# A change to a kernel

A Trainium2 kernel in raw Bass for eight cores. Each change is traced through the code before it is run; then its result is given, and at the end why.

## The inputs

From the reference program:

~~~python
kernel_name = 'mk_macaron_d1_jaxref_r4_f9b17d'
~~~

The reference program's inputs, by name, type and shape, before any split over the cores:

~~~text
L0_attn_x: float32 [4, 512, 512]
L0_attn_Wq: float32 [2048, 512]
L0_attn_Wk: float32 [2048, 512]
L0_attn_Wv: float32 [2048, 512]
L0_attn_Wa: float32 [2048, 512]
L0_attn_ba: float32 [2048]
L0_attn_Wb: float32 [16, 512]
L0_attn_bb: float32 [16]
L0_attn_qconv_w: float32 [2048, 4]
L0_attn_qconv_b: float32 [2048]
L0_attn_kconv_w: float32 [2048, 4]
L0_attn_kconv_b: float32 [2048]
L0_attn_vconv_w: float32 [2048, 4]
L0_attn_vconv_b: float32 [2048]
L0_attn_Wg: float32 [2048, 512]
L0_attn_Wo: float32 [512, 2048]
L0_attn_ln_w: float32 [128]
L0_attn_ln_b: float32 [128]
L0_ffn_lut: float32 [16]
L0_ffn_gate_idx: int32 [1376, 512]
L0_ffn_up_idx: int32 [1376, 512]
L0_ffn_down_idx: int32 [512, 1376]
~~~

## The kernel

This version passes the check below. Parts that the changes do not touch are left out, as marked.

~~~python
from contextlib import ExitStack
import concourse.bass as bass
from concourse import mybir
F32 = mybir.dt.float32
F32R = mybir.dt.float32r
BF16 = mybir.dt.bfloat16
I32 = mybir.dt.int32
U8 = mybir.dt.uint8
U16 = mybir.dt.uint16
ALU = mybir.AluOpType
ACT = mybir.ActivationFunctionType
CORES = 8
P = 128
B, T, HID = 4, 512, 512
H, D, K = 16, 128, 4
N = H
INTER, LUT = 1376, 16
KH = HID // P
OT = (INTER + P - 1) // P
# ... lines 20 to 22 left out
TL = T * B // CORES
TO = TL // P
SUP, BLK = 32, 8
NB = SUP // BLK
NSUP = T // SUP
QSUP = (T - TL) // SUP
def rows(o):
    return P if o < OT - 1 else OLAST
GU_AT = [2 * KH * P * o for o in range(OT)]
GU = sum(2 * KH * rows(o) for o in range(OT))
WD = OT * HID
def mid(ap, axis, n):
    a = ap.unsqueeze(axis)
    shape = list(a.shape)
    shape[axis] = n
    return a.broadcast_to(shape)
def after(eng, sem, n):
    if n > 0:
        eng.wait_ge(sem, n)
# ... lines 42 to 44 left out
    def sb(self, name, shape, dt=F32):
        return self.ctx.enter_context(self.nc.sbuf_tensor(f"{self.tag}_{name}", shape, dt))
    def ps(self, name, n=1, shape=(P, 512), dt=F32):
        t = [self.ctx.enter_context(self.nc.psum_tensor(f"{self.tag}_{name}{j}", list(shape), dt)) for j in range(n)]
        return t if n > 1 else t[0]
    def sem(self, name):
        return self.ctx.enter_context(self.nc.semaphore(f"{self.tag}_{name}"))
    def sems(self, name, n):
        return [self.sem(f"{name}{j}") for j in range(n)]
# ... lines 54 to 76 left out
        s_ = Space(nc, ctx, "f1")
# ... lines 78 to 315 left out
MATS = "kvqag"
BACK = K // 2 * 2
def projections(nc, xt, ident, w, w_in, x1, live, k_d, v_d, a_d, q_d, g_d, b_d, gk_d, gq_d, W, cw_d, ba, Wb, bb):
    with ExitStack() as ctx:
        s_ = Space(nc, ctx, "pr")
        HC = 4
# ... lines 322 to 331 left out
        be = s_.sb("be", [H, 2, T])
# ... lines 333 to 335 left out
        kq = [s_.sb(f"kq{j}", [P, NSUP + QSUP, HC, SUP]) for j in range(2)]
        res = {m: [s_.sb(f"{m}{j}", [P, sup[m], HC, SUP]) for j in range(2)] for m in "vag"}
        res["k"], res["q"] = [t[:, 0:NSUP] for t in kq], [t[:, NSUP:] for t in kq]
        FT, QT, BT = T // P, TL // P, P // BLK
# ... lines 340 to 344 left out
        dst = dict(zip("kvqag", (k_d, v_d, q_d, a_d, g_d)))
# ... lines 346 to 354 left out
        b_out, x_out = s_.sem("b_out"), s_.sem("x_out")
# ... lines 356 to 363 left out
        UNITS = [(h, m) for h in range(H) for m in MATS]
# ... lines 365 to 442 left out
            def gram(h):
                pe.wait_ge(kc_done, h + 1)
                pe.wait_ge(silu_done, conv_no(M * h + MATS.index("q")) + 1)
                after(pe, gram_cut, 2 * h)
                kqh = kq[h // HC % 2][:, :, h % HC, :]
                for f in range(FT):
                    own = kc[h % 2][:, f * P:(f + 1) * P]
                    if f < FT - QT:
                        last = pe.matmul(tp[0][:, f * P:(f + 1) * P], own, own, start=True, stop=True)
                    else:
                        both = kqh.rearrange("p (i c) t -> p i c t", c=QSUP)[:, 1:3, 4 * (f - QT):4 * (f - QT) + 4, :]
                        bank = tp[0][:, QT * P:] if f == FT - QT else tp[1][:, 0:QT * P]
                        last = pe.matmul(bank, own, both, start=True, stop=True)
                last.then_inc(gram_mm, 1)
# ... lines 457 to 483 left out
        def _(act):
# ... lines 485 to 504 left out
            for n, (h, m) in enumerate(UNITS):
# ... lines 506 to 508 left out
                lo, hi = cols(m)
# ... lines 510 to 536 left out
        def _(dve):
# ... lines 538 to 553 left out
            def cut(h):
# ... lines 555 to 560 left out
                dve.tensor_tensor(gm[:, FT:, :], tp[1][:, 0:QT * P].rearrange("p (f t) -> p f t", t=P), mid(own, 1, QT), ALU.mult).then_inc(gram_cut, 1)
            def blocks_of(h):
                dve.wait_ge(gram_cut, 2 * h + 2)
                for out, chunks in ((gk[:, 0:FT - QT + 1, h, :], gm[:, 0:FT - QT + 1, :]), (gk[:, FT - 1:, h, :], gm[:, FT:FT + 1, :]),
                                    (gq[:, :, h, :], gm[:, FT - 1::QT, :])):
                    ins = dve.tensor_reduce(out, chunks.rearrange("p f (b t) -> p f t b", t=BLK), mybir.AxisListType.X, ALU.add)
                ins.then_inc(gram_done, 1)
            for n, (h, m) in enumerate(UNITS):
# ... lines 569 to 575 left out
                i, lo, hi = MATS.index(m), *cols(m)
# ... lines 577 to 580 left out
                for j in range(1, K):
                    if j > 1:
                        dve.wait_ge(taps, (K - 2) * c + j - 1)
                    ins = dve.scalar_tensor_tensor(yt[:, j:wdt], p[:, 0:wdt - j], cw[:, h, i, K - 1 - j:K - j], yt[:, j:wdt],
                                                   ALU.mult, ALU.add)
                    ins.then_inc(taps if j < K - 1 else conv_done, 1)
# ... lines 587 to 592 left out
            dve.tensor_tensor(gk[:, :, :, :], gk[:, :, :, :], mid(nbT[:, :, :], 3, BLK), ALU.mult).then_inc(g_scaled, 1)
def scan(nc, k_d, v_d, a_d, q_d, b_d, gk_d, gq_d, o, al_d):
    with ExitStack() as ctx:
        s_ = Space(nc, ctx, "sc")
        GR = 2
        HG = N // GR
        HEADS = [slice(g * HG, (g + 1) * HG) for g in range(GR)]
        TILE = P // SUP
# ... lines 601 to 620 stand in the diff
        WF = two("WF", [P, HG, SUP])
        wS = two("wS", [CB, D])
        wF = two("wF", [P, TG, D])
        X = [s_.sb(f"X{g}", [CB, NB - 1, 2, HG * (SUP - BLK)]) for g in range(GR)]
        kx = s_.sb("kx", [P, NB, N, BLK])
        XF = [s_.sb(f"XF{g}", [P, TG, 2, TILE * SUP]) for g in range(GR)]
        kS = two("kS", [P, GR * TG, D])
        S = two("S", [P, HG, D])
# ... lines 629 to 639 stand in the diff
        pT = s_.ps("pT")
# ... lines 641 to 652 stand in the diff
        s_dec, s_sum, os_done = (sems(x, GR) for x in ("s_dec", "s_sum", "os_done"))
        om_done, o_step = sem("om_done"), sem("o_step")
        block = ctx.enter_context(nc.Block())
        def is_q(c):
            return c >= QSUP
# ... lines 658 to 667 stand in the diff
        XALL = XS + GR
        ROWS = TILE
        WFS = 2
        LAST = NSUP - 1
        al_no = lambda c: GR + (2 * GR + 1) * c
        kt_no = lambda c, g: g if c == 0 else al_no(c - 1) + 1 + g
        wf_no = lambda c, g: al_no(c) + 1 + GR + g
        def x_no(c, p):
# ... lines 676 to 695 stand in the diff
            return pC[g][:, 0:w].rearrange("p (i n t) -> p i n t", i=1 + is_q(c), n=HG)
        def incoming(g, c, j):
            return pc(g, c, j - 1) if j else pc(g, c - 1, NB - 1)
# ... lines 699 to 710 stand in the diff
            return [(of, i, r_) for i, r_ in UPDATES.get(p, ()) if 0 <= of < LAST - 1]
        def keys(eng, c):
            u = c % 2
            eng.wait_ge(in_done[u], loads(c))
            if c >= 2:
                eng.wait_ge(x_mm, x_no(c - 2, XS - 1) + 1)
                if c >= 3:
                    eng.wait_ge(x_mm, xf_no(c - 3, GR - 1) + 1)
# ... lines 719 to 754 stand in the diff
                if c < LAST - 1:
                    sp.wait_ge(t_out, al_no(c) + 1)
                    sp.dma_start(al_d[c], aT[:, :]).then_inc(al_st, 16)
                    sp.wait_ge(al_st, 16 * (c + 1))
# ... lines 759 to 780 stand in the diff
            pool.wait_ge(cleared, CLEARED)
            def decays(c):
                u = c % 2
                if c >= 2:
                    for g in range(GR):
                        pool.wait_ge(wf_done[g], WFS * (c - 1))
                        pool.wait_ge(zf[g], NB * (c - 1))
# ... lines 788 to 822 stand in the diff
                for lo, hi in ((0, NB),) if c < LAST else ((0, NB - 1), (NB - 1, NB)):
# ... lines 824 to 830 stand in the diff
                            ins.then_inc(om_done, 1)
            def state_decay(c, g):
                pool.wait_ge(al_ld, 16 * (c + 1))
                pool.wait_ge(z_mm[g], c + 1)
# ... lines 835 to 867 stand in the diff
                    rows_ = src.shape[1]
                    last = pe.transpose(pT[0:rows_, i * D:(i + 1) * D], src, ident[:, :])
                last.then_inc(t_mm, 1)
            def tiles(t, first):
                return [t[:, first + TILE * i:first + TILE * (i + 1), :].rearrange("p n t -> p (n t)") for i in range(TG)]
            def k_tiles(c, g):
                pe.wait_ge(in_done[c % 2], loads(c))
                turn(kt_no(c, g), tiles(k[c % 2], g * HG))
            def decay_rows(c):
                pe.wait_ge(dp_step, DP * (c + 1))
                turn(al_no(c), [suf[c % 2][:, 0, :]])
            def cross(c, j, g):
                u, rem = c % 2, SUP - (j + 1) * BLK
                if j == 0 and g == 0:
                    pe.wait_ge(kx_done, c + 1)
# ... lines 883 to 890 stand in the diff
                last.then_inc(x_mm, 1)
            def cross_super(c, g):
                Q = 1 + is_q(c + 1)
                after(pe, x_out, xf_no(c, g))
                for t in range(TG):
                    hs = slice(g * HG + t * TILE, g * HG + (t + 1) * TILE)
                    for i in range(Q):
                        at = (t * Q + i) * P
                        last = pe.matmul(pX[:, at:at + P], k[c % 2][:, hs, :].rearrange("p n t -> p (n t)"),
                                         kbq[(c + 1) % 2][:, i, hs, :], start=True, stop=True)
                last.then_inc(x_mm, 1)
            def z_start(c, g):
                u = c % 2
                pe.wait_ge(kb_done, c + 1)
                pe.wait_ge(in_done[u], loads(c))
# ... lines 906 to 912 left out
            def turn_w(c, g, j):
# ... lines 914 to 916 left out
                if is_q(c):
                    pe.wait_ge(os_done[g], NB * nq(c) + j + 1)
                    pe.wait_ge(r_out[g], NB * nq(c) + j + 1)
                pe.transpose(pC[g][0:CB, 0:D], W[g][:, j, :, :].rearrange("p n t -> p (n t)"), ident[:, :]).then_inc(w_mm[g], 1)
            def correct(c, g, j):
                pe.wait_ge(x_out, x_no(c, GR * j + g) + 1)
# ... lines 923 to 926 left out
            def correct_super(c, g):
                Q = 1 + is_q(c + 1)
                pe.wait_ge(wf_done[g], WFS * (c + 1))
                turn(wf_no(c, g), tiles(WF[g], 0))
                if is_q(c):
                    pe.wait_ge(os_done[g], NB * nq(c + 1))
                    pe.wait_ge(r_out[g], NB * nq(c + 1))
                pe.wait_ge(x_out, xf_no(c, g) + 1)
                pe.wait_ge(t_out, wf_no(c, g) + 1)
                for t in range(TG):
                    last = pe.matmul(pc(g, c, NB - 1)[:, :, t * TILE:(t + 1) * TILE, :], wF[g][:, t, :], XF[g][:, t, 0:Q, :],
                                     start=True, stop=True)
                last.then_inc(c_mm[g], 1)
            def update(c, g, i):
# ... lines 941 to 947 stand in the diff
                    pe.wait_ge(s_sum[g], ROWS * c + i - 1)
                at = slice(SUP * i, SUP * (i + 1))
                pe.wait_ge(s_dec[g], c + 1)
                pe.matmul(u_bank(g, i), ident[:, :], S[g][:, i::TILE, :], start=True, stop=False)
                for t in range(TG):
                    last = pe.matmul(u_bank(g, i)[:, t * D:(t + 1) * D], kS[c % 2][at, g * TG + t, :], wF[g][at, t, :],
                                     start=False, stop=(t == TG - 1))
                last.then_inc(u_mm[g], 1)
            def stay_busy(n):
                for _ in range(n):
                    pe.matmul(pW[:, :], busy[:, 0:P], busy[:, :], start=True, stop=True)
            pe.wait_ge(consts, CONSTS)
            pe.wait_ge(cleared, CLEARED)
# ... lines 961 to 968 stand in the diff
            for c in range(NSUP):
# ... lines 970 to 976 stand in the diff
                        correct_super(c, g)
                    if j < NB - 1 and more:
# ... lines 979 to 988 stand in the diff
                        update(*u)
                    if more and p in (3, 5):
                        z_start(c + 1, p // 4)
                    if more and p in (4, 5):
                        k_tiles(c + 1, p - 4)
                    if more and p in (1, 3):
                        cross_super(c, p // 2)
# ... lines 996 to 1011 stand in the diff
            def copy_k(c, g):
                after(act, u_mm[g], ROWS * (c - 1))
                turn(kt_no(c, g), kS[c % 2][:, g * TG:(g + 1) * TG, :].rearrange("p t d -> p (t d)"))
            def copy_decays(c):
                after(act, al_st, 16 * c)
                turn(al_no(c), aT[:, :], 1, N)
            def order_k(c):
                act.wait_ge(in_done[c % 2], loads(c))
                if c:
                    act.wait_ge(x_mm, x_no(c - 1, XS - 1) + 1)
                act.activation(kx[:, :, :, :], blocks(k[c % 2][:, :, :]), ACT.Copy).then_inc(kx_done, 1)
            def masked(dst, src, mask_, ins_of):
                for n in range(mask_.shape[1]):
                    ins = act.activation(dst[..., n, :], src[..., n, :], ACT.Copy, scale=mask_[:, n:n + 1])
                ins.then_inc(ins_of, 1)
            def x_mask(c, j, g):
                Q, rem = 1 + is_q(c), SUP - (j + 1) * BLK
                w = Q * HG * rem
                act.wait_ge(x_mm, x_no(c, GR * j + g) + 1)
# ... lines 1031 to 1033 left out
            def xf_mask(c, g):
                Q = 1 + is_q(c + 1)
                act.wait_ge(x_mm, xf_no(c, g) + 1)
# ... lines 1037 to 1039 left out
            def copy_state(c, g, i):
                act.wait_ge(u_mm[g], ROWS * c + i + 1)
                act.activation(S[g][:, i::TILE, :], u_bank(g, i).rearrange("p (t d) -> p t d", d=D), ACT.Copy).then_inc(s_sum[g], 1)
            act.wait_ge(consts, CONSTS)
            act.wait_ge(cleared, CLEARED)
# ... lines 1045 to 1052 stand in the diff
                more = c < LAST
                if more:
                    order_k(c + 1)
                for p in range(XALL if more else XS):
                    j, g = p // GR, p % GR
                    if j < NB - 1:
                        act.wait_ge(w_mm[g], (NB - 1) * c + j + 1)
                        after(act, c_mm[g], NB * c + j)
                        act.activation(wS[g][:, :], pC[g][0:CB, 0:D], ACT.Copy).then_inc(w_out[g], 1)
                    else:
                        after(act, u_mm[g], ROWS * c)
# ... lines 1064 to 1071 stand in the diff
                        copy_state(*u)
                    if more and p in (4, 5):
# ... lines 1074 to 1094 stand in the diff
                    m = NB * c + j
                    dve.wait_ge(c_mm[g], m)
                    dve.wait_ge(zf[g], m)
                    dve.tensor_tensor(zc, zt[g][:, 0:1 + Q, :, j * BLK:], zc, ALU.add).then_inc(z_add[g], 1)
# ... lines 1099 to 1126 stand in the diff
                if j == NB - 1 and c == LAST:
                    return
                if j < NB - 1:
                    after(dve, w_mm[g], (NB - 1) * (c - 1) + j + 1)
                    after(dve, wf_done[g], WFS * c)
                    dve.tensor_tensor(W[g][:, j, :, :], dec, src, ALU.mult).then_inc(w_done[g], 1)
                else:
                    dve.tensor_tensor(WF[g][:, :, j * BLK:], dec, src, ALU.mult).then_inc(wf_done[g], 1)
# ... lines 1135 to 1141 stand in the diff
                else:
                    dve.memset(zn, 0.0).then_inc(zf[g], 1)
            def carry_super(c, g):
                Q = is_q(c + 1)
                A = mid(mid(suf[c % 2][:, 0, HEADS[g]], 2, SUP), 1, 1 + Q)
                dve.wait_ge(z_mm[g], c + 1)
                dve.wait_ge(z_add[g], NB * c + NB - 1)
                dve.tensor_tensor(zt[g][:, 0:1 + Q, :, :], zbank(g)[:, 0:1 + Q], A, ALU.mult).then_inc(zf[g], 1)
            def to_end(c, g):
                dve.wait_ge(w_done[g], (NB - 1) * (c + 1))
                after(dve, t_mm, wf_no(c - 1, g) + 1 if c else 0)
                dst = WF[g][:, :, 0:SUP - BLK].rearrange("p n (j s) -> p j n s", s=BLK)
                dve.tensor_tensor(dst, W[g][:, :, :, :], mid(suf[c % 2][:, 1:NB, HEADS[g]], 3, BLK), ALU.mult).then_inc(wf_done[g], 1)
            def o_add(c, s):
                u = c % 2
                ov = blocks(o[:, nq(c), :, :])[:, :, :, s:]
                if s == 0:
                    for g in range(GR):
# ... lines 1160 to 1190 stand in the diff
            for c in range(NSUP):
                more = c < LAST
                work = spare(c)
                def between(*key):
                    for fn, args in work.get(key, ()):
# ... lines 1196 to 1227 stand in the diff
    with ExitStack() as ctx:
        s_ = Space(nc, ctx, "ou")
        C = TL // SUP
# ... lines 1231 to 1237 left out
        COLS = N * SUP // P
# ... lines 1239 to 1261 left out
        sem = s_.sem
        ln_in = sem("ln_in")
        g_in, w_in, gu_in, wd_in, x_in = (sem(n) for n in ("g_in", "w_in", "gu_in", "wd_in", "x_in"))
        consts_done, m_done, c_done, sq_done, v_done = (sem(n) for n in ("consts_done", "m_done", "c_done", "sq_done", "v_done"))
        e_done, r_done, rb_done, n_done, a_done, og_done = (sem(n) for n in ("e_done", "r_done", "rb_done", "n_done", "a_done", "og_done"))
# ... lines 1267 to 1273 left out
        def _(sp):
# ... lines 1275 to 1286 left out
        def _(pool):
# ... lines 1288 to 1300 left out
        def _(pe):
# ... lines 1302 to 1307 left out
            def var(c):
                pe.wait_ge(sq_done, c + 1)
                for i in range(COLS):
                    at = c * COLS + i
# ... lines 1312 to 1314 left out
            def spread(c):
                pe.wait_ge(r_done, 1 + c // (C // 2))
                after(pe, n_done, c - 1)
                for i in range(COLS):
                    at = c * COLS + i
# ... lines 1320 to 1349 left out
            for a in range(OT):
                m = rows(a)
                after(pe, h_done, a - 1)
                for mat, (bank, s) in enumerate(((pm, gate_done), (pv, up_done))):
                    for k in range(KH):
                        at = GU_AT[a] + (mat * KH + k) * m
# ... lines 1356 to 1434 left out
        return nc.dram_tensor(name, tuple(shape), F32, kind="Internal").ap()
    gu_d, wd_d, x1 = scratch("gu_d", [P, GU]), scratch("wd_d", [P, WD]), scratch("x1_d", [TL, HID])
    k_d, v_d, a_d = (scratch(n, [P, NSUP, N, SUP]) for n in ("k_d", "v_d", "a_d"))
    q_d, g_d = (scratch(n, [P, NSUP - QSUP, N, SUP]) for n in ("q_d", "g_d"))
    b_d, al_d = scratch("b_d", [NSUP, 2, N, SUP]), scratch("al_d", [NSUP, N, D])
    gk_d, gq_d = scratch("gk_d", [NSUP, NB, BLK, N, BLK]), scratch("gq_d", [NSUP - QSUP, NB, BLK, N, BLK])
    with ExitStack() as ctx:
        s_ = Space(nc, ctx, "ab")
# ... lines 1443 to 1481 left out
~~~

## The check

Each version is built for the chip and then run in the instruction-level simulator with its race detector on. The run must end, and the outputs must be finite and agree with the reference within bounds. A version can fail by a data race, a semaphore race, a deadlock, NaN or inf, wrong values, a read of memory that it has not written, or a refusal by the build. The simulator fills memory that was never written with NaN and refuses most reads of bytes that still belong to an earlier tile.

## Change 1, to the kernel above

~~~diff
--- before.py
+++ after.py
@@ -601,20 +601,22 @@
         TG = HG // TILE
         CB = HG * BLK
         two = lambda name, shape: [s_.sb(f"{name}{u}", shape) for u in range(2)]
-        k, v, a = (two(x, [P, N, SUP]) for x in "kva")
+        k, a = (two(x, [P, N, SUP]) for x in "ka")
         b = two("b", [P, 2, N, SUP])
         kbq = two("kbq", [P, 2, N, SUP])
         r = two("r", [P, N, SUP])
-        Dp = two("Dp", [P, NB, N, BLK + 1, BLK + 1])
+        Dp = s_.sb("Dp", [P, NB, N, BLK, BLK + 1])
+        D0 = two("D0", [P, NB, N, BLK + 1])
+        DE = two("DE", [P, NB, N, BLK])
         suf = two("suf", [P, NB + 1, N])
-        KROW = [N * sum(BLK - 1 - i for i in range(s)) for s in range(BLK)]
-        QROW = [N * sum(BLK - i for i in range(s)) for s in range(BLK + 1)]
-        KP, QP = KROW[BLK - 1], QROW[BLK]
-        kk = s_.sb("kk", [P, NB, KP])
-        G = two("G", [P, NB, KP])
-        kq = s_.sb("kq", [P, NB, QP])
-        Gq = two("Gq", [P, NB, QP])
-        tmp = two("tmp", [P, HG, BLK])
+        HB = BLK // 2
+        Gr = s_.sb("Gr", [P, BLK - 1, NB, N, BLK])
+        KN = two("KN", [P, 2, NB, N, HB, HB])
+        KF = two("KF", [P, NB, N, HB, HB])
+        pq = s_.sb("pq", [P, 2 * NB * N, 3])
+        Gq = two("Gq", [P, NB, BLK, N, BLK])
+        tmp = two("tmp", [P, HG, HB, HB])
+        red = two("red", [P, HG, HB])
         z0 = s_.sb("z0", [P, HG, BLK])
         zt = two("zt", [P, 2, HG, SUP])
         W = two("W", [P, NB - 1, HG, BLK])
@@ -629,11 +631,10 @@
         aT = s_.sb("aT", [N, D])
         Ab = s_.sb("Ab", [P, N, D])
         ident = s_.sb("ident", [P, P])
-        ones = s_.sb("ones", [P, P])
         busy = s_.sb("busy", [P, 512], BF16)
         mask = s_.sb("mask", [CB, HG])
         mask_t = s_.sb("mask_t", [P, TILE])
-        pG = s_.ps("pG")
+        pU = s_.ps("pU")
         pZ = s_.ps("pZ", GR)
         pC = s_.ps("pC", GR)
         pX = s_.ps("pX")
@@ -641,12 +642,14 @@
         pW = s_.ps("pW")
         sem, sems = s_.sem, s_.sems
         consts, cleared = sem("consts"), sem("cleared")
-        CONSTS, CLEARED = 9, 8
-        in_done = sems("in_done", 2)
-        kb_done, r_done, kk_done, dp_step, kq_done = (sem(x) for x in ("kb_done", "r_done", "kk_done", "dp_step", "kq_done"))
-        G_mm, G_out, x_mm, x_out, kx_done = (sem(x) for x in ("G_mm", "G_out", "x_mm", "x_out", "kx_done"))
+        CONSTS, CLEARED = 8, 13
+        in_done, v_in, gq_in = sems("in_done", 2), sems("v_in", 2), sems("gq_in", 2)
+        g_in = sem("g_in")
+        kb_done, r_done, dp_step, de_done = (sem(x) for x in ("kb_done", "r_done", "dp_step", "de_done"))
+        f_done, n_step = sem("f_done"), sem("n_step")
+        x_mm, x_out, kx_done = (sem(x) for x in ("x_mm", "x_out", "kx_done"))
         t_mm, t_out, al_st, al_ld = (sem(x) for x in ("t_mm", "t_out", "al_st", "al_ld"))
-        dg_done, dq_done = sem("dg_done"), sem("dq_done")
+        dq_done = sem("dq_done")
         z_mm, w_mm, w_out, c_mm, u_mm = (sems(x, GR) for x in ("z_mm", "w_mm", "w_out", "c_mm", "u_mm"))
         chain, w_done, wf_done, zf, z_add = (sems(x, GR) for x in ("chain", "w_done", "wf_done", "zf", "z_add"))
         r_out = sems("r_out", GR)
@@ -658,10 +661,10 @@
         def nq(c):
             return max(0, c - QSUP)
         def loads(c):
-            return 16 * sum(5 if is_q(i) else 4 for i in range(c % 2, c + 1, 2))
+            return 16 * sum(4 if is_q(i) else 3 for i in range(c % 2, c + 1, 2))
         def blocks(ap):
             return ap.rearrange("p n (j t) -> p j n t", j=NB)
-        CH = 2 * BLK
+        CH = 9
         CHAIN = NB * CH
         DP = BLK + NB
         XS = GR * (NB - 1)
@@ -676,20 +679,6 @@
             return p if c == 0 else XS + XALL * (c - 1) + p + min(p // 2, GR)
         def xf_no(c, g):
             return x_no(c + 1, 2 * g + 1) + 1
-        K_AT, Q_AT = {1: 0, 2: 1, 4: 2, 5: 3}, {0: 0, 1: 1, 2: 2, 3: 3, 4: 4}
-        def grams(c, p):
-            qs = [("q", c, Q_AT[p])] if p in Q_AT and is_q(c) else []
-            ks = [("k", c + 1, K_AT[p])] if p in K_AT and c < LAST else []
-            return qs + ks
-        GRAMS = [("k", 0, j) for j in range(NB)] + [m for c in range(NSUP) for p in range(XALL if c < LAST else XS) for m in grams(c, p)]
-        G_NO = {m: i for i, m in enumerate(GRAMS)}
-        def gram_bank(m):
-            kind, c, i = m
-            if kind == "k":
-                return kk[:, i, :], G[c % 2][:, i, :], pG[:, 0:KP]
-            if i == 0:
-                return kq[:, :, 0:QROW[1]], Gq[c % 2][:, :, 0:QROW[1]], pG[:, :].rearrange("p (j x) -> p j x", j=NB)
-            return kq[:, i - 1, QROW[1]:], Gq[c % 2][:, i - 1, QROW[1]:], pG[:, 0:QP - QROW[1]]
         def pc(g, c, j):
             c, rem = (c, SUP - (j + 1) * BLK) if j < NB - 1 else (c + 1, SUP)
             w = (1 + is_q(c)) * HG * rem
@@ -699,12 +688,12 @@
         def solved(g, c, j):
             return incoming(g, c, j)[:, 0, :, 0:BLK]
         def u_bank(g, i):
-            bank = (pX if i % 2 else pZ[0]) if g == 0 else pZ[1 - i % 2]
+            bank = (pU if i % 2 else pZ[0]) if g == 0 else pZ[1 - i % 2]
             return bank[:, 0:TG * D]
         def zbank(g):
             return pZ[g][:, :].rearrange("p (i n t) -> p i n t", i=2, t=SUP)
         FILL_START, FILL_CROSS = 8, 3
-        FILLS, FILLQ = (4, 4, 4, 4, 4, 4, 2, 8), (2, 1, 0, 0, 0, 0, 2, 6)
+        FILLS, FILLQ = (4, 4, 4, 4, 4, 4, 2, 8), (3, 3, 3, 3, 3, 3, 2, 6)
         UPDATES = {6: ((0, 0), (0, 1), (0, 2)), 7: ((0, 3), (1, 0)), 0: ((1, 1),), 1: ((1, 2),), 2: ((1, 3),)}
         def updates(c, p):
             of = c if p >= XS else c - 1
@@ -719,36 +708,45 @@
                 for g in range(GR):
                     after(eng, z_mm[g], c - 2)
             eng.tensor_tensor(kbq[u][:, 0, :, :], k[u][:, :, :], b[u][:, 1, :, :], ALU.mult).then_inc(kb_done, 1)
-            eng.wait_ge(kb_done, c + 1)
-            if c:
-                eng.wait_ge(G_mm, G_NO["k", c - 1, NB - 1] + 1)
-            kv, kbv = blocks(k[u][:, :, :]), blocks(kbq[u][:, 0, :, :])
-            for s in range(BLK - 1):
-                m = BLK - 1 - s
-                ins = eng.tensor_tensor(kk[:, :, KROW[s]:KROW[s + 1]].rearrange("p j (n t) -> p j n t", n=N),
-                                         kbv[:, :, :, s + 1:], kv[:, :, :, s:s + 1].broadcast_to([P, NB, N, m]), ALU.mult)
-            ins.then_inc(kk_done, 1)
         @block.sync
         def _(sp):
             def load(c):
                 u = c % 2
                 if c >= 2:
-                    sp.wait_ge(kk_done, c - 1)
+                    sp.wait_ge(kb_done, c - 1)
                     sp.wait_ge(dp_step, DP * (c - 1))
                     sp.wait_ge(r_done, c - 1)
                     sp.wait_ge(kx_done, c - 1)
                     sp.wait_ge(x_mm, xf_no(c - 2, GR - 1) + 1)
                     sp.wait_ge(t_mm, kt_no(c - 2, GR - 1) + 1)
                     if is_q(c - 2):
-                        sp.wait_ge(kq_done, nq(c - 1))
                         for g in range(GR):
                             sp.wait_ge(z_mm[g], c - 1)
-                for dst, src in ((k, k_d), (a, a_d), (v, v_d)):
+                for dst, src in ((k, k_d), (a, a_d)):
                     sp.dma_start(dst[u][:, :, :], src[:, c]).then_inc(in_done[u], 16)
                 sp.dma_start(b[u][:, :, :, :], b_d[c:c + 1].broadcast_to([P, 2, N, SUP])).then_inc(in_done[u], 16)
                 if is_q(c):
                     sp.dma_start(kbq[u][:, 1, :, :], q_d[:, c - QSUP]).then_inc(in_done[u], 16)
+            def load_grams(c):
+                after(sp, f_done, c)
+                after(sp, n_step, 12 * (c - 1) + 6)
+                for j in range(NB):
+                    src = gk_d[c:c + 1, j, 1:].rearrange("c t n s -> c t (n s)").broadcast_to([P, BLK - 1, N * BLK])
+                    sp.dma_start(Gr[:, :, j, :, :].rearrange("p t n s -> p t (n s)"), src).then_inc(g_in, 16)
+            def load_values(c):
+                u = c % 2
+                if c >= 2:
+                    for g in range(GR):
+                        sp.wait_ge(chain[g], CHAIN * (c - 1))
+                    after(sp, om_done, BLK * nq(c - 1))
+                sp.dma_start(r[u][:, :, :], v_d[:, c]).then_inc(v_in[u], 16)
+            def load_queries(c):
+                u = c % 2
+                after(sp, o_step, BLK * nq(c - 1))
+                sp.dma_start(Gq[u][:, :, :, :, :], gq_d[c - QSUP:c - QSUP + 1].broadcast_to([P, NB, BLK, N, BLK])).then_inc(gq_in[u], 16)
             load(0)
+            load_values(0)
+            load_grams(0)
             for c in range(NSUP):
                 if c < LAST:
                     load(c + 1)
@@ -759,22 +757,26 @@
                     for g in range(GR):
                         after(sp, s_dec[g], c)
                     sp.dma_start(Ab[:, :, :], al_d[c:c + 1].broadcast_to([P, N, D])).then_inc(al_ld, 16)
+                if c < LAST:
+                    load_grams(c + 1)
+                    load_values(c + 1)
+                    if is_q(c + 1):
+                        load_queries(c + 1)
         @block.gpsimd
         def _(pool):
             identity_step(pool, ident, consts)
-            pool.memset(ones[:, :], 1.0).then_inc(consts, 1)
             pool.memset(mask[:, :], 1.0).then_inc(consts, 1)
-            pool.wait_ge(consts, 4)
+            pool.wait_ge(consts, 3)
             pool.affine_select(out=mask[:, :], in_=mask[:, :], compare_op=ALU.is_ge, fill=0.0, base=0,
                                pattern=[[-BLK, HG]], channel_multiplier=1).then_inc(consts, 1)
-            pool.wait_ge(consts, 5)
+            pool.wait_ge(consts, 4)
             pool.affine_select(out=mask[:, :], in_=mask[:, :], compare_op=ALU.is_ge, fill=0.0, base=BLK - 1,
                                pattern=[[BLK, HG]], channel_multiplier=-1).then_inc(consts, 1)
             pool.memset(mask_t[:, :], 1.0).then_inc(consts, 1)
-            pool.wait_ge(consts, 7)
+            pool.wait_ge(consts, 6)
             pool.affine_select(out=mask_t[:, :], in_=mask_t[:, :], compare_op=ALU.is_ge, fill=0.0, base=0,
                                pattern=[[-SUP, TILE]], channel_multiplier=1).then_inc(consts, 1)
-            pool.wait_ge(consts, 8)
+            pool.wait_ge(consts, 7)
             pool.affine_select(out=mask_t[:, :], in_=mask_t[:, :], compare_op=ALU.is_ge, fill=0.0, base=SUP - 1,
                                pattern=[[SUP, TILE]], channel_multiplier=-1).then_inc(consts, 1)
             pool.wait_ge(consts, CONSTS)
@@ -788,35 +790,56 @@
                         if is_q(c - 2):
                             pool.wait_ge(os_done[g], NB * nq(c - 1))
                     pool.wait_ge(t_mm, al_no(c - 2) + 1)
+                after(pool, de_done, c)
                 pool.wait_ge(in_done[u], loads(c))
                 n = DP * c
                 for s in range(BLK, 0, -1):
                     av = blocks(a[u][:, :, :])[:, :, :, s - 1:s]
                     after(pool, dp_step, n if s < BLK else 0)
-                    pool.tensor_tensor(Dp[u][:, :, :, s - 1, s:], Dp[u][:, :, :, s, s:],
-                                       av.broadcast_to([P, NB, N, BLK + 1 - s]), ALU.mult).then_inc(dp_step, 1)
+                    dst = Dp[:, :, :, s - 2, s:] if s > 1 else D0[u][:, :, :, 1:]
+                    pool.tensor_tensor(dst, Dp[:, :, :, s - 1, s:], av.broadcast_to([P, NB, N, BLK + 1 - s]), ALU.mult).then_inc(dp_step, 1)
                     n += 1
-                pool.tensor_tensor(r[u][:, :, :], v[u][:, :, :], b[u][:, 0, :, :], ALU.mult).then_inc(r_done, 1)
                 for j in range(NB - 1, -1, -1):
                     pool.wait_ge(dp_step, n)
-                    pool.tensor_tensor(suf[u][:, j, :], suf[u][:, j + 1, :], Dp[u][:, j, :, 0, BLK], ALU.mult).then_inc(dp_step, 1)
+                    pool.tensor_tensor(suf[u][:, j, :], suf[u][:, j + 1, :], D0[u][:, j, :, BLK], ALU.mult).then_inc(dp_step, 1)
                     n += 1
-            def queries(c):
+                pool.wait_ge(v_in[u], 16 * (c // 2 + 1))
+                pool.tensor_tensor(r[u][:, :, :], r[u][:, :, :], b[u][:, 0, :, :], ALU.mult).then_inc(r_done, 1)
+            def solve_rows(c):
                 u = c % 2
-                if nq(c):
-                    pool.wait_ge(G_mm, G_NO["q", c - 1, NB] + 1)
-                for s in range(BLK):
-                    m = BLK - s
-                    ins = pool.tensor_tensor(kq[:, :, QROW[s]:QROW[s + 1]].rearrange("p j (n t) -> p j n t", n=N),
-                                             blocks(kbq[u][:, 1, :, :])[:, :, :, s:],
-                                             blocks(k[u][:, :, :])[:, :, :, s:s + 1].broadcast_to([P, NB, N, m]), ALU.mult)
-                ins.then_inc(kq_done, 1)
+                pool.wait_ge(g_in, 16 * NB * (c + 1))
+                pool.wait_ge(dp_step, DP * (c + 1))
+                if c >= 2:
+                    for g in range(GR):
+                        pool.wait_ge(chain[g], CHAIN * (c - 1))
+                n = 12 * c
+                dec = Dp[:, :, :, :, :].rearrange("p j n s t -> p (j n) s t")
+                gram = Gr[:, :, :, :, :].rearrange("p t j n s -> p t (j n) s")
+                for h in range(2):
+                    kn = KN[u][:, h, :, :, :, :].rearrange("p j n t s -> p (j n) t s")
+                    for t in range(1, HB):
+                        at = HB * h + t
+                        pool.tensor_tensor(kn[:, :, t, 0:t], gram[:, at - 1, :, HB * h:at], dec[:, :, HB * h:at, at], ALU.mult).then_inc(n_step, 1)
+                pool.tensor_tensor(KF[u][:, :, :, :, :].rearrange("p j n t s -> p (j n) t s"),
+                                   gram[:, HB - 1:, :, 0:HB].rearrange("p t n s -> p n t s"),
+                                   dec[:, :, 0:HB, HB:BLK].rearrange("p n s t -> p n t s"), ALU.mult).then_inc(f_done, 1)
+                f = KN[u][:, :, :, :, :, :].rearrange("p h j n t s -> p (h j n) (t s)")
+                pool.wait_ge(n_step, n + 6)
+                pool.tensor_tensor(pq[:, :, 0:2], f[:, :, 9:15:5], f[:, :, 4:10:5], ALU.mult).then_inc(n_step, 1)
+                pool.tensor_tensor(pq[:, :, 2:3], f[:, :, 14:15], f[:, :, 8:9], ALU.mult).then_inc(n_step, 1)
+                pool.wait_ge(n_step, n + 8)
+                pool.tensor_tensor(f[:, :, 8:14:5], f[:, :, 8:14:5], pq[:, :, 0:2], ALU.add).then_inc(n_step, 1)
+                pool.tensor_tensor(f[:, :, 12:13], f[:, :, 12:13], pq[:, :, 2:3], ALU.add).then_inc(n_step, 1)
+                pool.wait_ge(n_step, n + 10)
+                pool.tensor_tensor(pq[:, :, 2:3], f[:, :, 13:14], f[:, :, 4:5], ALU.mult).then_inc(n_step, 1)
+                pool.wait_ge(n_step, n + 11)
+                pool.tensor_tensor(f[:, :, 12:13], f[:, :, 12:13], pq[:, :, 2:3], ALU.add).then_inc(n_step, 1)
             def q_pairs(c):
                 u = c % 2
-                pool.wait_ge(G_out, G_NO["q", c, NB] + 1)
+                pool.wait_ge(gq_in[u], 16 * (nq(c) // 2 + 1))
                 for s in range(BLK):
-                    f = Gq[u][:, :, QROW[s]:QROW[s + 1]].rearrange("p j (n t) -> p j n t", n=N)
-                    pool.tensor_tensor(f, f, Dp[u][:, :, :, s + 1, s + 1:], ALU.mult).then_inc(dq_done, 1)
+                    f = Gq[u][:, :, s, :, s:]
+                    pool.tensor_tensor(f, f, Dp[:, :, :, s, s + 1:], ALU.mult).then_inc(dq_done, 1)
             def o_mult(c):
                 u = c % 2
                 pool.wait_ge(dq_done, BLK * nq(c + 1))
@@ -824,7 +847,7 @@
                     for g in range(GR):
                         pool.wait_ge(r_out[g], NB * nq(c) + hi)
                     for s in range(BLK):
-                        f = Gq[u][:, lo:hi, QROW[s]:QROW[s + 1]].rearrange("p j (n t) -> p j n t", n=N)
+                        f = Gq[u][:, lo:hi, s, :, s:]
                         e = blocks(r[u][:, :, :])[:, lo:hi, :, s:s + 1]
                         ins = pool.tensor_tensor(f, f, e.broadcast_to([P, hi - lo, N, BLK - s]), ALU.mult)
                         if hi == NB:
@@ -835,33 +858,24 @@
                 after(pool, s_sum[g], ROWS * c)
                 pool.tensor_tensor(S[g][:, :, :], S[g][:, :, :], Ab[:, HEADS[g], :], ALU.mult).then_inc(s_dec[g], 1)
             decays(0)
-            pool.wait_ge(kk_done, 1)
+            solve_rows(0)
             keys(pool, 1)
             for c in range(NSUP):
                 if c and is_q(c - 1):
-                    q_pairs(c - 1)
                     o_mult(c - 1)
                 if c < LAST:
                     decays(c + 1)
+                    solve_rows(c + 1)
                 if c < LAST - 1:
                     state_decay(c, 0)
+                    state_decay(c, 1)
                 if c < LAST and is_q(c + 1):
-                    queries(c + 1)
-                if c < LAST - 1:
-                    state_decay(c, 1)
+                    q_pairs(c + 1)
                 if c + 2 < NSUP:
                     keys(pool, c + 2)
-            q_pairs(LAST)
             o_mult(LAST)
         @block.tensor
         def _(pe):
-            def gram(m):
-                kind, c, i = m
-                if i == 0:
-                    pe.wait_ge(kk_done if kind == "k" else kq_done, c + 1 if kind == "k" else nq(c) + 1)
-                src, _, bank = gram_bank(m)
-                after(pe, G_out, G_NO[m])
-                pe.matmul(bank, ones[:, :], src, start=True, stop=True).then_inc(G_mm, 1)
             def turn(no, srcs):
                 after(pe, t_out, no)
                 for i, src in enumerate(srcs):
@@ -883,8 +897,6 @@
                     pe.wait_ge(kb_done, c + 1)
                     pe.wait_ge(in_done[u], loads(c))
                 after(pe, x_out, x_no(c, GR * j + g))
-                if j == 0 and g == 0 and c >= 2:
-                    pe.wait_ge(s_sum[0], ROWS * (c - 1))
                 for i in range(1 + is_q(c)):
                     last = pe.matmul(pX[0:CB, i * HG * rem:(i + 1) * HG * rem], kx[:, j, HEADS[g], :].rearrange("p n t -> p (n t)"),
                                      kbq[u][:, i, HEADS[g], (j + 1) * BLK:], start=True, stop=True)
@@ -941,7 +953,7 @@
                 if i == 0:
                     pe.wait_ge(zf[g], NB * (c + 1))
                 elif g == 0 and i == 1:
-                    pe.wait_ge(x_out, x_no(c + 1, XS - 1) + 1)
+                    after(pe, s_sum[0], ROWS * c)
                 elif i == 1:
                     pe.wait_ge(s_sum[0], ROWS * c + 3)
                 else:
@@ -961,8 +973,6 @@
             stay_busy(FILL_START)
             for g in range(GR):
                 k_tiles(0, g)
-            for m in GRAMS[0:NB]:
-                gram(m)
             for p in range(XS):
                 cross(0, p // GR, p % GR)
                 stay_busy(FILL_CROSS)
@@ -970,7 +980,6 @@
                 more = c < LAST
                 for p in range(XALL if more else XS):
                     j, g = p // GR, p % GR
-                    first, others = grams(c, p)[:1], grams(c, p)[1:]
                     if j < NB - 1:
                         turn_w(c, g, j)
                     else:
@@ -979,10 +988,6 @@
                         cross(c + 1, j, g)
                     if j < NB - 1:
                         correct(c, g, j)
-                    for m in first:
-                        gram(m)
-                    for m in others:
-                        gram(m)
                     if p == 0 and more:
                         decay_rows(c)
                     for u in updates(c, p):
@@ -996,16 +1001,12 @@
                     stay_busy((FILLQ if is_q(c) else FILLS)[p])
         @block.scalar
         def _(act):
-            def copy_G(m):
-                kind, c, i = m
-                _, dst, src = gram_bank(m)
-                act.wait_ge(G_mm, G_NO[m] + 1)
+            def ends(c):
+                u = c % 2
+                act.wait_ge(dp_step, DP * c + BLK)
                 for g in range(GR):
-                    if kind == "k":
-                        after(act, chain[g], CHAIN * (c - 1))
-                if kind == "q":
-                    after(act, o_step, BLK * (nq(c) - 1))
-                act.activation(dst, src, ACT.Copy).then_inc(G_out, 1)
+                    after(act, wf_done[g], WFS * (c - 1))
+                act.activation(DE[u][:, :, :, :], Dp[:, :, :, :, BLK], ACT.Copy).then_inc(de_done, 1)
             def turn(no, dst, n=TG, lanes=P):
                 act.wait_ge(t_mm, no + 1)
                 act.activation(dst, pT[0:lanes, 0:n * D], ACT.Copy).then_inc(t_out, 1)
@@ -1045,8 +1046,7 @@
             order_k(0)
             for g in range(GR):
                 copy_k(0, g)
-            for m in GRAMS[0:NB]:
-                copy_G(m)
+            ends(0)
             for p in range(XS):
                 x_mask(0, p // GR, p % GR)
             for c in range(NSUP):
@@ -1064,8 +1064,6 @@
                         turn(wf_no(c, g), wF[g][:, :, :].rearrange("p t d -> p (t d)"))
                     if j < NB - 1 and more:
                         x_mask(c + 1, j, g)
-                    for m in grams(c, p):
-                        copy_G(m)
                     if p == 0 and more:
                         copy_decays(c)
                     for u in updates(c, p):
@@ -1074,21 +1072,17 @@
                         copy_k(c + 1, p - 4)
                     if more and p in (1, 3):
                         xf_mask(c, p // 2)
+                    if more and p == XS:
+                        ends(c + 1)
         @block.vector
         def _(dve):
-            def k_pairs(c, s):
-                u, m = c % 2, BLK - 1 - s
-                if s == 0:
-                    dve.wait_ge(dp_step, DP * (c + 1))
-                    dve.wait_ge(G_out, G_NO["k", c, NB - 1] + 1)
-                f = G[u][:, :, KROW[s]:KROW[s + 1]].rearrange("p j (n t) -> p j n t", n=N)
-                dve.tensor_tensor(f, f, Dp[u][:, :, :, s + 1, s + 1:BLK], ALU.mult).then_inc(dg_done, 1)
             def at(c, j):
                 return CHAIN * c + CH * j
             def begin(c, g, j):
                 u, n, Q = c % 2, at(c, j), is_q(c)
                 rb, rp = r[u][:, HEADS[g], j * BLK:(j + 1) * BLK], solved(g, c, j)
                 if j == 0 and g == 0:
+                    dve.wait_ge(dp_step, DP * (c + 1))
                     dve.wait_ge(r_done, c + 1)
                 src, zc = z0[:, :, :], incoming(g, c, j)
                 if c or j:
@@ -1099,28 +1093,36 @@
                     dve.wait_ge(z_add[g], m)
                     src = rp
                 after(dve, chain[g], n)
-                dve.tensor_tensor(rp, src, Dp[u][:, j, HEADS[g], 0, 0:BLK], ALU.mult).then_inc(chain[g], 1)
+                dve.tensor_tensor(rp, src, D0[u][:, j, HEADS[g], 0:BLK], ALU.mult).then_inc(chain[g], 1)
                 dve.wait_ge(chain[g], n + 1)
                 dve.tensor_tensor(rp, rb, rp, ALU.add).then_inc(chain[g], 1)
                 if Q:
-                    dve.tensor_tensor(o[:, nq(c), HEADS[g], j * BLK:(j + 1) * BLK], zc[:, 1, :, 0:BLK], Dp[u][:, j, HEADS[g], 0, 1:],
+                    dve.tensor_tensor(o[:, nq(c), HEADS[g], j * BLK:(j + 1) * BLK], zc[:, 1, :, 0:BLK], D0[u][:, j, HEADS[g], 1:],
                                       ALU.mult).then_inc(os_done[g], 1)
-            def mult(c, g, j, s):
-                u, m, n = c % 2, BLK - 1 - s, at(c, j) + 2 + 2 * s
-                f = G[u][:, j, KROW[s] + g * HG * m:KROW[s] + (g + 1) * HG * m].rearrange("p (n t) -> p n t", n=HG)
-                if j == 0 and s == 0:
-                    dve.wait_ge(dg_done, (BLK - 1) * (c + 1))
+            def mult(c, g, j, i):
+                u, n = c % 2, at(c, j) + 2 + (0, 2, 5)[i]
+                f = KF[u][:, j, HEADS[g]] if i == 1 else KN[u][:, i // 2, j, HEADS[g]]
+                x = solved(g, c, j)[:, :, HB * (i // 2):HB * (i // 2) + HB]
+                if j == 0 and i == 0:
+                    dve.wait_ge(f_done, c + 1)
+                    dve.wait_ge(n_step, 12 * (c + 1))
                 dve.wait_ge(chain[g], n)
-                dve.tensor_tensor(tmp[g][:, :, 0:m], f, solved(g, c, j)[:, :, s:s + 1].broadcast_to([P, HG, m]),
-                                  ALU.mult).then_inc(chain[g], 1)
-            def add(c, g, j, s):
-                m, n = BLK - 1 - s, at(c, j) + 2 + 2 * s
-                rb = solved(g, c, j)[:, :, s + 1:]
-                dve.wait_ge(chain[g], n + 1)
-                dve.tensor_tensor(rb, tmp[g][:, :, 0:m], rb, ALU.add).then_inc(chain[g], 1)
+                dve.tensor_tensor(tmp[g][:, :, :, :], f, mid(x, 2, HB), ALU.mult).then_inc(chain[g], 1)
+            def total(c, g, j, i):
+                n = at(c, j) + 3 + (0, 2, 5)[i]
+                x = solved(g, c, j)
+                dst = (x[:, :, 0:HB], red[g][:, :, :], x[:, :, HB:])[i]
+                dve.wait_ge(chain[g], n)
+                dve.tensor_reduce(dst, tmp[g][:, :, :, :], mybir.AxisListType.X, ALU.add).then_inc(chain[g], 1)
+            def lower(c, g, j):
+                x = solved(g, c, j)[:, :, HB:]
+                dve.wait_ge(chain[g], at(c, j) + 6)
+                dve.tensor_tensor(x, red[g][:, :, :], x, ALU.add).then_inc(chain[g], 1)
             def finish(c, g, j):
                 u = c % 2
-                src, dec = solved(g, c, j), Dp[u][:, j, HEADS[g], 1:, BLK]
+                src, dec = solved(g, c, j), DE[u][:, j, HEADS[g], :]
+                if j == 0:
+                    dve.wait_ge(de_done, c + 1)
                 dve.wait_ge(chain[g], at(c, j + 1))
                 if is_q(c):
                     dve.tensor_copy(r[u][:, HEADS[g], j * BLK:(j + 1) * BLK], src).then_inc(r_out[g], 1)
@@ -1135,7 +1137,7 @@
             def carry(c, g, j):
                 Q = is_q(c)
                 rem = SUP - (j + 1) * BLK
-                A = mid(mid(Dp[c % 2][:, j, HEADS[g], 0, BLK], 2, rem), 1, 1 + Q)
+                A = mid(mid(D0[c % 2][:, j, HEADS[g], BLK], 2, rem), 1, 1 + Q)
                 zn = zt[g][:, 0:1 + Q, :, (j + 1) * BLK:]
                 if c or j:
                     dve.tensor_tensor(zn, A, incoming(g, c, j)[:, :, :, BLK:], ALU.mult).then_inc(zf[g], 1)
@@ -1160,31 +1162,30 @@
                         dve.wait_ge(os_done[g], NB * nq(c + 1))
                 dve.wait_ge(om_done, BLK * nq(c) + s + 1)
                 after(dve, o_step, BLK * nq(c) + s)
-                dve.tensor_tensor(ov, ov, Gq[u][:, :, QROW[s]:QROW[s + 1]].rearrange("p j (n t) -> p j n t", n=N),
-                                  ALU.add).then_inc(o_step, 1)
+                dve.tensor_tensor(ov, ov, Gq[u][:, :, s, :, s:], ALU.add).then_inc(o_step, 1)
             dve.memset(busy[:, :], 1.0).then_inc(cleared, 1)
             dve.memset(z0[:, :, :], 0.0).then_inc(cleared, 1)
+            dve.memset(Dp[:, :, :, :, :].rearrange("p j n s t -> p (j n) (s t)")[:, :, 1::BLK + 2], 1.0).then_inc(cleared, 1)
             for u in range(2):
-                diagonal = Dp[u][:, :, :, :, :].rearrange("p j n s t -> p (j n) (s t)")[:, :, ::BLK + 2]
-                dve.memset(diagonal, 1.0).then_inc(cleared, 1)
+                dve.memset(KN[u][:, :, :, :, :, :], 0.0).then_inc(cleared, 1)
+                dve.memset(D0[u][:, :, :, 0:1], 1.0).then_inc(cleared, 1)
                 dve.memset(suf[u][:, :, :], 1.0).then_inc(cleared, 1)
                 dve.memset(S[u][:, :, :], 0.0).then_inc(cleared, 1)
+            dve.wait_ge(cleared, CLEARED - 2)
+            for u in range(2):
+                dve.memset(KN[u][:, :, :, :, :, :].rearrange("p h j n t s -> p (h j n) (t s)")[:, :, ::HB + 1], 1.0).then_inc(cleared, 1)
             dve.wait_ge(cleared, CLEARED)
             keys(dve, 0)
-            for s in range(BLK - 1):
-                k_pairs(0, s)
-            LEAD = 4
             def spare(c):
                 w = {}
                 def put(cond, key, fn, *args):
                     if cond:
                         w.setdefault(key, []).append((fn, args))
                 more = c < LAST
-                for g, phase in enumerate(("first", "second")):
-                    put(more, (3, phase, 1), to_end, c, g)
-                    put(more, (3, phase, 3), carry_super, c, g)
-                for i in range(BLK - 1):
-                    put(more, (3, "second", 2 + min(i, 4)), k_pairs, c + 1, i)
+                put(more, (3, "first", 2), to_end, c, 0)
+                put(more, (3, "first", 4), carry_super, c, 0)
+                put(more, (3, "second", 0), to_end, c, 1)
+                put(more, (3, "second", 2), carry_super, c, 1)
                 for i in range(BLK):
                     put(c > 0 and is_q(c - 1), (1 + i // 4, "second", 1 + i % 4), o_add, c - 1, i)
                 return w
@@ -1196,32 +1197,34 @@
                         fn(*args)
                 for j in range(NB):
                     begin(c, 0, j)
-                    for s in range(LEAD):
-                        mult(c, 0, j, s)
-                        between(j, "first", 2 * s)
-                        add(c, 0, j, s)
-                        between(j, "first", 2 * s + 1)
+                    mult(c, 0, j, 0)
                     if j < NB - 1:
                         carry(c, 0, j)
+                    total(c, 0, j, 0)
+                    between(j, "first", 2)
+                    mult(c, 0, j, 1)
+                    between(j, "first", 4)
                     begin(c, 1, j)
-                    between(j, "both", 0)
-                    for s in range(LEAD, BLK - 1):
-                        mult(c, 0, j, s)
-                        mult(c, 1, j, s - LEAD)
-                        add(c, 0, j, s)
-                        add(c, 1, j, s - LEAD)
-                    mult(c, 1, j, LEAD - 1)
+                    total(c, 0, j, 1)
+                    mult(c, 1, j, 0)
+                    lower(c, 0, j)
+                    total(c, 1, j, 0)
+                    mult(c, 0, j, 2)
+                    mult(c, 1, j, 1)
+                    total(c, 0, j, 2)
+                    total(c, 1, j, 1)
                     finish(c, 0, j)
-                    add(c, 1, j, LEAD - 1)
+                    lower(c, 1, j)
                     if j < NB - 1:
                         carry(c, 1, j)
-                    for s in range(LEAD, BLK - 1):
-                        mult(c, 1, j, s)
-                        between(j, "second", 2 * (s - LEAD))
-                        add(c, 1, j, s)
-                        between(j, "second", 2 * (s - LEAD) + 1)
+                    between(j, "second", 0)
+                    between(j, "second", 1)
+                    mult(c, 1, j, 2)
+                    between(j, "second", 2)
+                    between(j, "second", 3)
+                    total(c, 1, j, 2)
+                    between(j, "second", 4)
                     finish(c, 1, j)
-                    between(j, "second", 6)
             for s in range(BLK):
                 o_add(LAST, s)
 def out_ffn(nc, o, g_d, x1, out, Wo, lnw_d, lnb_d, gu_d, wd_d):
~~~

### Trace

1. The diff, in order:
 - Buffers: `v`, `kk`, `G`, `kq`, `ones` go. `Dp` becomes single with 8 rows. `D0`, `DE`, `Gr`, `KN`, `KF`, `pq`, `red` are new; `Gq`, `tmp` change shape.
 - PSUM: `pG` becomes `pU`, now used by `u_bank(0, odd)`.
 - Semaphores: `CONSTS` 8, `CLEARED` 13, `CH` 9; new `v_in`, `gq_in`, `g_in`, `de_done`, `f_done`, `n_step`.
 - SP: `load` loses v; `load_grams`, `load_values`, `load_queries` are added.
 - Pool: `decays` is reworked, `solve_rows` added, `queries` removed, `q_pairs` moved earlier.
 - PE: gram matmuls go; the waits of `cross` and `update` change.
 - ACT: `copy_G` goes, `ends` arrives.
 - DVE: `k_pairs` goes; `mult/total/lower` replace `mult/add`; `spare` and the loop are reordered.

2. Space. Dp/D0/DE take 18432+4608+4096 = 27136 bytes against 41472. Gr, KN, KF, pq, Gq, tmp, red take 14336+16384+8192+1536+32768+1024+256 = 74496 against 49664. With v (4096) and ones (512) gone, growth is 5888. The printed scan tiles sum to about 179.9 KB, and `o` adds 16 KiB if it is resident, giving about 196 KB of about 208 KiB. Left-out allocations of the caller are unknown. PSUM: pU, pZ×2, pC×2, pX, pT, pW = 8 banks, as before.

3. Row shift of Dp. Old row i+1 is new row i, so the ones on the old diagonal (i,i) sit at flat (i-1)*9+i = 1, 11, ..., 71. `1::BLK + 2` hits exactly these. `s=8` writes row 6 col 8 from row 7 col 8. `s=1` writes `D0[1:]` from row 0, and D0 column 0 is memset to 1. The steps are 8+4 = DP. `DE` copies column 8 of all 8 rows, matching old `1:, BLK`.

4. Constants. busy, z0, Dp and 4×2 memsets give 11 = `CLEARED - 2`; the two diagonals give 13. The zeros of KN are finished before its diagonal is written. consts: without `ones`, every later wait drops by one to 8. Both counts hold.

5. Is the algebra right? Flat index is 4t+s. n_step: six products, then pq0 = M21·M10, pq1 = M32·M21, pq2 = M32·M20 (reads f8 before its update), reaching 8. f8, f13 and f12 are added (10), pq2 = (M31+M32·M21)·M10 (11), f12 added (12). That is I+M+M²+M³ for a strictly lower 4×4 M. The diagonal and upper zeros survive, and rows are refreshed every super. `gram[at-1]` is t=at since the load starts at `1:`. Its scale `nbT` lies on the partition position, which becomes dimension t, as `kbv[s+1:]` did. KF uses t=4..7, s=0..3.

6. Are the grams written? `gram` puts k at chunks 0, 1, 2, 4 and q at 3, 5; `blocks_of` sends 0:3 and 4 to gk and 3::2 to gq. The stores are in left-out lines.

7. Chain counts per block: begin 2, mult0 3, total0 4, mult1 5, total1 6, lower 7, mult2 8, total2 9 = CH. mult waits at 2, 4, 7, total at 3, 5, 8, lower at 6. In the loop, lower(0) precedes mult(0,2), and total(1,1) precedes lower(1). Each wait is met by an earlier instruction. Each product has one PSUM input and one SBUF input; reduce outputs are fp32 in PSUM or SBUF. All are legal for VectorE.

8. Gr reuse. `load_grams(c)` waits `f_done` c and `n_step` 12(c-1)+6, which covers the seven readers of c-1. g_in receives 64 per super and Pool waits `64*(c+1)`; the next load starts only after that wait passed. The Trainium skill warns that two DMAs in flight on one semaphore can blur counts; here only the full group total is waited for.

9. r as the landing place of v. For c≥2 the chain wait covers begin's read at c-2. The `tensor_copy` of `finish` counts in r_out, not chain. Does it race the load? For query supers `om_done >= BLK*nq(c-1)` is required, and o_mult waits r_out, so it is covered; for others the copy does not occur. v_in: c=2 waits 32 on parity 0, after the first 16 were consumed.

10. Gq. load_queries(8) and (9) have o_step 0; (10) waits 8, the o_adds of 8. gq_in waits are 16, 16, 32. The readers `q_pairs`, `o_mult`, `o_add` are chained by dq_done, om_done, o_step.

11. Single Dp. ACT's `ends(c)` waits `DP*c + BLK`, and decays(c+1) waits `de_done` c+1. solve_rows(c) is behind Pool's wait for n+11. q_pairs(c+1) reads row 6 cols 7:9, and decays(c+2) first writes row 6 col 8. Pool's only dq_done wait between them covers q_pairs(c). This is a read followed by a write on one engine over the same partitions; the skill says core k takes its own 16 partitions of each Pool instruction in turn, and its stale-data warning concerns reads from other cores' partitions. It stays the riskiest access, but the order is on one core's stream.

12. DE[u] is rewritten after `WFS*(c-1)`, past finish(c-2). KN/KF wait `chain` of c-2. D0 readers end before decays(c+2) passes zf, wf_done and os_done.

13. pU. update(c,0,1) waits s_sum[0] ≥ 4c, the previous i=3 copy; i=3 waits 4c+2, the i=1 copy. pX now has only cross products, so the dropped s_sum and x_out waits guarded nothing left.

14. Deadlock? Pool iteration c: decays(c+1) needs v(c+1). SP reaches it after al_d(c) (PE p=0 of c), `f_done` c+1 (Pool iteration c-1), chain through c-1, and o_mult(c-1), issued earlier. q_pairs(c+1) needs o_add(c-1), done in DVE super c at j=1,2, whose inputs all precede. ends(c+1) at ACT p=6 needs only the first eight steps of decays(c+1). The last trip skips loads, ends and decays together. No cycle appears.

15. `spare` keys: first 2 and 4, second 0 to 4 are all called. to_end(c,0) at (3, first) has three w_done; carry_super has z_add 4c+3 after begin.

16. Operand shapes: the Pool products have at most three free dims. The KN memset names five, and they are contiguous; the Gq load names four, contiguous as well. Whether the builder folds them is not shown.

17. Forecast: no count, index or wait was found broken. The riskiest new access is the Dp rewrite after `q_pairs`, closed by Pool's per-core order. Residual doubt is on that unsemaphored pair and on the contiguous memset. A pass is expected.

Verdict before the run: it passes the check (chance of passing: 77 in 100).

### Result

The version failed with a semaphore race.

~~~text
SemaphoreRace: Pool (I-4472) increments semaphore 169:sc_kb_done from 1 to 2 and is not ordered after PE (I-5655)'s wait for it >= 1, which can be met by DVE (I-10567) (incremented it to 1) and also by this update: on hardware the wait may pass after either.
~~~

## Trying a fix

The message concerns `kb_done`. `keys(dve, 0)` raises it to 1, and Pool's `keys(pool, 1)` raises it to 2. PE waits for at least 1 in `cross(0, 0, 0)` or `z_start(0, g)`. `keys(pool, 1)` waits only for `in_done[1]`, so nothing orders its increment after PE's wait or after DVE's increment. If Pool came first, PE could read `kbq[0]` before DVE wrote it. The change replaced `pool.wait_ge(kk_done, 1)` with `solve_rows(0)`; the old wait followed DVE's `keys`, whose `kb_done` wait followed its product. Pool must again follow DVE's first count. A wait before `keys(pool, 1)` supplies that for every waiter, including SP's `load(2)`, which now waits for `kb_done` at least 1. Later counts all come from Pool in order. The other new semaphores each have one incrementing engine or queue.

~~~diff
--- before.py
+++ after.py
@@ -860,4 +860,5 @@
             decays(0)
             solve_rows(0)
+            pool.wait_ge(kb_done, 1)
             keys(pool, 1)
             for c in range(NSUP):
~~~

Pool's increment to 2 now follows DVE's increment to 1, so both PE's and SP's waits for 1 have one meaning. DVE's `keys(dve, 0)` needs only `cleared` and the first loads, so the new wait closes no cycle; it adds no count and no space. A second fault may have been hidden: the rewrite of the single `Dp` after `q_pairs` rests on Pool's own order. That is the main doubt. Chance of passing: 77 in 100.

The patched version failed with a data race.

~~~text
RaceCondition: Single-core race (core 0)
WRITE(sc_Dp) without proper synchronization with prior op READ(sc_Dp) which is Pool instruction #370, but this WRITE is only synchronized with Pool instructions through #362.
Prior Instruction I-4999 :  PL TensorTensor out=[dt.float32@sc_Gq0_set+774:[[4096, 128], [1024, 4], [8, 16], [1, 2]]] in=[dt.float32@sc_Gq0_set+774:[[4096, 128], [1024, 4], [8, 16], [1, 2]], dt.float32@sc_Dp_set+61:[[4608, 128], [72, 64], [1, 2]]] op=AluOpType.mult  update:S[sc_dq_done]++1
Current Instruction I-5014 :  PL TensorTensor wait:S[sc_in_done1]>=256 out=[dt.float32@sc_Dp_set+62:[[4608, 128], [72, 64]]] in=[dt.float32@sc_Dp_set+71:[[4608, 128], [72, 64]], dt.float32@sc_a1_set+7:[[512, 128], [8, 4], [32, 16]]] op=AluOpType.mult  update:S[sc_dp_step]++1
  Fi
~~~

### A second try, on top of the first

The `kb_done` message is gone; another fault that it hid now shows. The message, cut after "Fi", sets I-5014's write to `Dp` against I-4999's read. Offset 61 is row 6, columns 7 and 8: `q_pairs(8)` at `s = 6`, on `Gq0`. Offset 62 is row 6, column 8: the first write of `decays(9)`, since `loads(9)` is 256. The new write has Pool synchronized only through #362, but the read is #370. `o_mult(8)` waits for `dq_done` only afterwards. Step 11 named this pair but accepted Pool's order as enough. The change's single `Dp`, where `Dp[u]` alternated before, set it off. `decays(c)` must wait until `q_pairs(c - 1)` has ended, at `BLK * nq(c)`, 8 for `c = 9`. Placed beside the `de_done` wait, it guards every super.

~~~diff
--- before.py
+++ after.py
@@ -792,4 +792,5 @@
                     pool.wait_ge(t_mm, al_no(c - 2) + 1)
                 after(pool, de_done, c)
+                after(pool, dq_done, BLK * nq(c))
                 pool.wait_ge(in_done[u], loads(c))
                 n = DP * c
~~~

All eight `dq_done` increments of `q_pairs(c - 1)` precede `decays(c)` in Pool's stream, so the wait is reachable and closes no cycle. It gives 0 through super 8, where `after` emits nothing, then 8 to 56. The solve's readers already lie behind `n_step` waits. The patch adds no buffer. What remains is a further hidden race in the query supers or a numeric error; the other printed reuses appear to have waits. Chance of passing: 84 in 100.

The patched version passed the check.

The pass confirms both waits under the check (not run on a chip). The `kb_done` wait cures a real race. The `dq_done` wait orders the reported pair, though a core would finish its own share first; for this pair it likely only meets the check's rule. The first cause names "`z_start(0, g)`", but the printed calls are `z_start(c + 1, p // 4)`; of the two it names, only `cross(0, 0, 0)` waits for 1.

## Why change 1 failed

The first rule is the settled one: an increment that a wait did not count is safe if ordered after the wait or after the increments it counted. Before the change, `pool.wait_ge(kk_done, 1)` gave the second order. Pool's remaining waits reach DVE only through `cleared`, which comes before `keys(dve, 0)`. On a chip PE could read `kbq[0]` unwritten, if Pool overtook DVE, an unlikely timing, not run.

The second rule is the check's: issue order alone does not order a write after an earlier read on Pool; a wait must reach that read or a later compute instruction, or an explicit drain must come between. Two `Dp` buffers and `o_mult`'s `dq_done` wait protected it before. By the Trainium skill's page on GPSIMD, core k starts the next instruction once its own share is finished, so this pair, on the same partitions, is likely harmless on a chip.

The trace in hindsight. No step visited the first fault. Step 1 names `kk` as removed but never lists `pool.wait_ge(kk_done, 1)` or the waits cut from `keys`. Step 14 looks at Pool's waits for cycles only. Listing every `then_inc(kb_done, 1)` would have shown two engines, and asking what held Pool back would have found no wait on DVE's `keys`.

Step 11 found the second pair, called it the riskiest access and saw that the only `dq_done` wait between was one super short. It then took per-core order as enough. That may serve a chip, but the check asks for a wait that reaches the read. For the `KF` product the step's reading held: its read precedes the instruction that brings `n_step` to `n + 11`, Pool waits for that count, and the patched version passed with no wait on `f_done` in `decays`. Step 17's "no count, index or wait was found broken" covers less than it claims.

To carry over. When a change removes a stage and its semaphore, and another semaphore is incremented by two engines, check whether the removed wait was what ordered those increments against a third engine's wait. When it also makes a double buffer single, find for each rewrite a wait that reaches the last read, or a later compute instruction of the engine that reads, even when one engine does both (there an explicit drain between the two serves too).
